# A change to a kernel

A Trainium2 kernel in raw Bass. Each change is traced through the code before it is run; then its result is given, and at the end why.

## The inputs

From the reference program:

~~~python
kernel_name = 'mk_gnn_resnorm_d1_gnn_r32_ce6c53'
~~~

The reference program's inputs, by name, type and shape:

~~~text
x: float32 [3125, 128]
src: int32 [53125]
dst: int32 [53125]
edge_attr_64: float32 [53125, 64]
L0_gnn_u: float32 [1, 4]
L0_gnn_W1: float32 [192, 128]
L0_gnn_b1: float32 [128]
L0_gnn_g1: float32 [128]
L0_gnn_be1: float32 [128]
L0_gnn_W2: float32 [256, 256]
L0_gnn_b2: float32 [256]
L0_gnn_g2: float32 [256]
L0_gnn_be2: float32 [256]
L0_gnn_Wl: float32 [256, 128]
L0_gnn_bl: float32 [128]
~~~

## The kernel

This version passes the check below. Parts that the changes do not touch are left out, as marked.

~~~python
from contextlib import ExitStack
import concourse.bass as bass
from concourse import mybir
F32 = mybir.dt.float32
BF16 = mybir.dt.bfloat16
I32 = mybir.dt.int32
ALU = mybir.AluOpType
ACT = mybir.ActivationFunctionType
AX_X = mybir.AxisListType.X
P = 128
EPS = 1e-5
TINY = 1e-20
TILES = 4
GROUP = TILES * P
U = 4
KEEP = 3
WIN = 64
BEYOND = 64
WIDE = 256
def gnn_kernel(nc, x, src, dst, ea, W1, b1, g1, be1, W2, b2, g2, be2, Wl, bl, out):
    N, F = x.shape
    E, FE = ea.shape
    H2 = W2.shape[1] // P
    NT = 25
    PN = N // NT
    NG = (E + GROUP - 1) // GROUP
    NI = NG // U
    assert F == P and FE * 2 == P and NT * PN == N and NG == NI * U and H2 == 2
    LAST = E - (NG - 1) * GROUP
    LP = LAST // TILES
    LR = LAST - LP * TILES
    PAD = N
    YROWS = 25 * P
    NB = (N + WIDE) // WIDE
    NAGG = NB * WIDE
    assert NAGG >= N + WIN and NI % 2 == 0
    CH = 4 * PN
    CHUNKS = [(c, min(CH, N - c)) for c in range(0, N, CH)]
    NC = len(CHUNKS)
    DVE_MEAN = 2
    DVE_RELU = 6
    BATCH = [(t, min(4, NT - t)) for t in range(0, NT, 4)]
    DVE_NORM = [int(3 <= b < len(BATCH) - 1) for b in range(len(BATCH))]
    POOL_Z = list(range(1, len(BATCH) - 1))
    XLOADS = [BATCH[0:1], BATCH[1:2], BATCH[2:4], BATCH[4:]]
    YSAVES = [BATCH[0:2], BATCH[2:4], BATCH[4:6], BATCH[6:]]
    ytab = nc.dram_tensor("ytab", (YROWS, F), F32, kind="Internal").ap()
    h2x_dram = nc.dram_tensor("h2x_dram", (NT, P, H2 * PN), F32, kind="Internal").ap()
    spill = nc.dram_tensor("spill", (NI, P, TILES * F), F32, kind="Internal").ap()
    rc_dram = nc.dram_tensor("rc_dram", (N,), F32, kind="Internal").ap()
    hot_dram = nc.dram_tensor("hot_dram", (NI, P, U * TILES * WIN), BF16, kind="Internal").ap()
    ctx = ExitStack()
    with ctx:
        def sb(name, shape, dt=F32):
            return ctx.enter_context(nc.sbuf_tensor(name, shape, dt))
        def pb(name, shape):
            return ctx.enter_context(nc.psum_tensor(name, shape, F32))
        def sem(name):
            return ctx.enter_context(nc.semaphore(name))
        GF = TILES * F
# ... lines 61 to 74 left out
        srci = sb("srci", [P, TILES, NG], I32)
# ... lines 76 to 88 left out
        RCN = NI // 2 - 5
        RCP = (N - 1) // RCN // 8 * 8
        XTP = NT // RCN
        NODEIN = 16 * ((H2 + 1) * (RCN + 1) + 3 + 3 * H2)
        TAB = 16 * (len(YSAVES) + 1)
        ghot = work2[:, :, :].rearrange("p q w -> p (q w)")
        wsum = srci[:, :, :].rearrange("p j g -> p (j g)").bitcast(F32)[:, 0:U * WIN].rearrange(
            "p (q w) -> p q w", q=U)
        giota = hotb[:, :, :].rearrange("p q w -> p (q w)").bitcast(F32)
        at = NI * KEEP * GF
        def tail(n):
            nonlocal at
            at -= n
            return res[:, at:at + n]
# ... lines 103 to 114 left out
        def head(n):
            nonlocal near
            near += n
            return res[:, near - n:near]
# ... lines 119 to 135 left out
        mv2 = head(2 * H2)
        assert H2 * N + NT * F + (H2 + H2 + 1) * P <= 9 * KEEP * GF and near <= (NI - 3) * KEEP * GF
        w2x = agg[:, 0:H2 * P]
        h2x = agg[:, H2 * P:H2 * P + H2 * PN]
        assert NT == NI - 1 and all((i + 1) * KEEP * GF <= NI * KEEP * GF - N + i * PN for i in range(NT))
        psT = [pb(f"psT{i}", [P, 512]) for i in range(2)]
        psH = [pb(f"psH{i}", [P, GF]) for i in range(2)]
        psC = [pb(f"psC{i}", [P, GF]) for i in range(2)]
        psS = pb("psS", [P, 512])
        psX = pb("psX", [P, 512])
        psA = [psH[0], psH[1], psC[0], psC[1]]
        negu = psX[:, 0:F].unsqueeze(1).broadcast_to([P, TILES, F])
        BANK = [psT[0], psT[1], psS] + psA
        s_x = [sem(f"x_loaded{k}") for k in range(len(XLOADS))]
# ... lines 150 to 157 left out
        s_dv = sem("dve_chain")
        s_rowf = sem("rows_as_float")
        s_rowt = sem("rows_turned")
        s_idx = sem("indices_ready")
        s_xps = sem("x_turned_psum")
        s_xt = sem("xt_ready")
        s_yps = sem("y_psum")
        s_ysb = sem("y_ready")
        s_zr = sem("zeros_ready")
        s_tab = sem("table_written")
        x_ps = sem("w2_x_psum")
        x_out = sem("w2_x_copied")
        x_saved = sem("w2_x_saved")
        ea_loaded = [sem(f"ea_loaded{i}") for i in range(2)]
        ea_turned = sem("ea_turned")
        eat_ready = sem("eat_ready")
        prod_ready = sem("ea_product_ready")
        gathered = [sem(f"gathered{i}") for i in range(U)]
        h_ready = sem("h_ready")
        sq_ready = sem("sq_ready")
        h_summed = sem("h_summed")
        sq_summed = sem("sq_summed")
        s_folded = sem("sums_folded")
        spilled = sem("spilled")
        hotb_ready = sem("hotb_ready")
        cnt_ps = sem("cnt_psum_ready")
        cnt_added = sem("cnt_added")
        s_set = sem("memory_preset")
        s_bn1 = sem("bn1_chain")
        s_sqrt1 = sem("bn1_sqrt")
        s_uin = sem("diag_u_ready")
        s_ups = sem("u_spread")
        reload = sem("group_back")
        slot_passed = sem("slot_passed")
        hot_saved = sem("hot_saved")
        hot_back = [sem(f"hot_back{i}") for i in range(2)]
        sums_over = sem("sums_over")
# ... lines 195 to 227 left out
        s_z = sem("z_ready")
# ... lines 229 to 240 left out
        def c(i, n=1):
            return col[:, i:i + n]
        def resg(i, q):
            return res[:, bass.ds((i * KEEP + q) * GF, GF)]
        def slot(i, q):
            return resg(i, q) if q < KEEP else away
        def sq_fold(k):
            return sq[:, 0, k * F:(k + 1) * F]
        def tiles(g):
            return g.rearrange("p (j f) -> p j f", j=TILES)
        def first(i, q, back_by):
            return isinstance(i, int) and U * i + q < back_by
        def normalise(act, b, zv, zov):
            t0, n = BATCH[b]
            act.wait_ge(s_ln, b + 1)
            for t in range(t0, t0 + n - DVE_NORM[b]):
                act.activation(zov[:, t, :], zv[:, t, :], ACT.Identity, bias=nm3[0:PN, t:t + 1],
                               scale=rs3[0:PN, t:t + 1]).then_inc(s_zo, 1)
        def counts_out(q):
            q.dma_start(cntc[0:PN, :], cnt[0:1, 0:N]).then_inc(s_cc, 16)
        def counts_to_dram(q):
            q.wait_ge(s_rc, 2)
            q.dma_start(rc_dram.rearrange("(p t) -> p t", t=NT), cntc[0:PN, :]).then_inc(s_rcd, 16)
        def counts_back(q, k):
            q.dma_start(cnt[:, bass.ds(k * RCP, RCP)], rc_dram[bass.ds(k * RCP, RCP)].partition_broadcast(P)
                        ).then_inc(s_rcb, 16)
        def last_counts_back(q):
            q.dma_start(cnt[:, RCN * RCP:N], rc_dram[RCN * RCP:N].partition_broadcast(P)).then_inc(s_rcb, 16)
        def invert_counts(dve):
            dve.wait_ge(s_cc, 16)
            dve.tensor_scalar(cntc[0:PN, :], cntc[0:PN, :], 1.0, None, ALU.max).then_inc(s_rc, 1)
            dve.wait_ge(s_rc, 1)
            dve.reciprocal(cntc[0:PN, :], cntc[0:PN, :]).then_inc(s_rc, 1)
        def general(dve, resg):
# ... lines 275 to 283 left out
            dve.tensor_tensor(loc[:, :, :], loc[:, :, :],
                              psT[0][:, 0:NG].unsqueeze(1).broadcast_to([P, TILES, NG]), ALU.add).then_inc(g_iota, 1)
            with dve.Fori(0, NI) as i:
                for q in range(U):
# ... lines 288 to 294 left out
                    with dve.Fori(0, NB) as b:
# ... lines 296 to 300 left out
                        dve.wait_ge(g_hot, NB * g + b + 1)
                        dve.tensor_scalar(now, now, float(WIDE), None, ALU.add).then_inc(g_iota, 1)
                        dve.wait_ge(g_summed, NB * g + b + 1)
                        a = agg[:, bass.ds(b * WIDE, WIDE)]
                        n = cnt[:, bass.ds(b * WIDE, WIDE)]
                        dve.tensor_tensor(a, a, psH[0][:, 0:WIDE], ALU.add)
                        dve.tensor_tensor(n, n, psH[1][:, 0:WIDE], ALU.add).then_inc(g_added, 1)
                        dve.wait_ge(g_added, NB * g + b + 1)
            none = res[:, NI * KEEP * GF - NAGG:NI * KEEP * GF]
# ... lines 310 to 319 left out
        def _(sp):
            def load_lists():
                sp.wait_ge(s_rowset, 1)
                for r, d in ((srow, src), (drow, dst)):
                    sp.dma_start(r[0:NG - 1, :].bitcast(I32),
                                  d[0:(NG - 1) * GROUP].rearrange("(g e) -> g e", e=GROUP)).then_inc(s_rows, 16)
                    sp.dma_start(r[NG - 1:NG, 0:LAST].bitcast(I32),
                                  d[(NG - 1) * GROUP:E].rearrange("(g e) -> g e", g=1)).then_inc(s_rows, 16)
# ... lines 328 to 350 left out
            def load_ea(i, q):
                if not first(i, q, 2):
                    sp.wait_ge(ea_turned, U * i + q - 1)
                s = ea_loaded[q % 2]
                sp.dma_start(ear[:, q % 2, :],
                             ea[bass.ds((i * U + q) * GROUP, GROUP), :].rearrange(
                                 "(p j) f -> p (j f)", j=TILES)).then_inc(s, 16)
# ... lines 358 to 381 left out
            sp.dma_start(ear[LP + 1:P, 1, :],
                         zr[n1:n1 + n2].rearrange("(p f) -> p f", f=TILES * FE)).then_inc(s, 16)
            sp.wait_ge(spilled, 16 * NI)
            sp.wait_ge(hot_saved, 16 * NI)
            sp.wait_ge(s_folded, 3)
            wide = sp.value_load(rowi[0:1, 0:1], min_val=0, max_val=N)
            def load_hot(i, par):
                sp.dma_start((hotb, hotb2)[par][:, :, :].rearrange("p q w -> p (q w)"),
                             hot_dram[bass.ds(i, 1), :, :].rearrange("a p w -> (a p) w")
                             ).then_inc(hot_back[par], 16)
            def load_back(i):
                sp.wait_ge(m_ready, U * i + 1)
                sp.sem_inc(slot_passed, 1)
                sp.wait_ge(reload, 16 * (i + 1))
                sp.sem_inc(slot_passed, 1)
                sp.dma_start(resg(i, 0), spill[bass.ds(i + 1, 1), :, :].rearrange("a p f -> (a p) f")
                             ).then_inc(reload, 16)
            h2v = h2.rearrange("p (h t c) -> p h t c", h=H2, t=NT)
            xnv2 = xn[0:PN, :].rearrange("p (t f) -> p t f", t=NT)
            def load_nodes(k, half):
                for h in range(H2 if half == 0 else 0):
                    sp.dma_start(h2v[:, h, bass.ds(k * XTP, XTP), :],
                                 h2x_dram[bass.ds(k * XTP, XTP), :, h * PN:(h + 1) * PN].rearrange("t p c -> p t c")
                                 ).then_inc(s_nodein, 16)
                if half == 1:
                    sp.dma_start(xnv2[:, bass.ds(k * XTP, XTP), :],
                                 x[bass.ds(k * XTP * PN, XTP * PN), :].rearrange("(t p) f -> p t f", p=PN)
                                 ).then_inc(s_nodein, 16)
                    counts_back(sp, k)
            def load_rest():
                last_counts_back(sp)
                for h in range(H2):
                    sp.dma_start(h2v[:, h, RCN * XTP:NT, :],
                                 h2x_dram[RCN * XTP:NT, :, h * PN:(h + 1) * PN].rearrange("t p c -> p t c")
                                 ).then_inc(s_nodein, 16)
                sp.dma_start(xnv2[:, RCN * XTP:NT, :],
                             x[RCN * XTP * PN:N, :].rearrange("(t p) f -> p t f", p=PN)).then_inc(s_nodein, 16)
            def load_weights():
                sp.dma_start(w2, W2[F:2 * F, :]).then_inc(s_nodein, 16)
                sp.dma_start(wl.rearrange("p (k c) -> p k c", k=H2), Wl.rearrange("(k p) c -> p k c", k=H2)
                             ).then_inc(s_nodein, 16)
                sp.dma_start(blr[0:PN, :], bl.partition_broadcast(PN)).then_inc(s_nodein, 16)
            with sp.If(wide < WIN):
                load_hot(0, 0)
                sp.dma_start(back, spill[0, :, :]).then_inc(reload, 16)
# ... lines 427 to 430 left out
                def load_step(i, par):
                    sp.wait_ge(hotf_ready, U * (i - 1))
                    sp.sem_inc(slot_passed, 1)
                    load_hot(i, par)
                    load_back(i - 1)
# ... lines 436 to 438 left out
                sp.wait_ge(s_rcd, 16)
                with sp.Fori(2, 5) as k:
                    for par in range(2):
                        load_step(2 * k + par, par)
                load_weights()
                with sp.Fori(5, NI // 2) as k:
                    for par in range(2):
                        load_step(2 * k + par, par)
                        load_nodes(k - 5, par)
                load_rest()
            with sp.Else():
                sp.dma_start(back, spill[0, :, :]).then_inc(g_back, 16)
                with sp.Fori(1, NI) as i:
                    sp.wait_ge(g_m, U * i)
                    sp.sem_inc(slot_passed, 1)
                    sp.dma_start(back, spill[bass.ds(i, 1), :, :].rearrange("a p f -> (a p) f")
                                 ).then_inc(g_back, 16)
                sp.wait_ge(g_m, NG)
# ... lines 457 to 459 left out
                sp.wait_ge(s_rcd, 16)
                with sp.Fori(0, RCN) as k:
                    for half in range(2):
                        load_nodes(k, half)
# ... lines 464 to 475 left out
        def _(pool):
            pool.memset(srow.bitcast(I32), PAD)
            pool.memset(drow.bitcast(I32), PAD).then_inc(s_rowset, 1)
            pool.memset(ident[:, :], 0.0).then_inc(s_pool, 1)
            pool.wait_ge(s_pool, 1)
            pool.affine_select(out=ident[:, :], in_=ident[:, :], compare_op=ALU.not_equal, fill=1.0, base=0,
                               pattern=[[-1, P]], channel_multiplier=1).then_inc(s_ident, 1)
            pool.memset(zeros, 0.0).then_inc(s_zr, 1)
            pool.iota(iota[:, :], [[1, WIN]], base=0, channel_multiplier=0,
                      allow_small_or_imprecise_dtypes=True)
            pool.memset(onesb[:, :], 1.0)
            pool.memset(ones[:, :], 1.0)
            pool.memset(epsc[:, :], EPS)
            pool.memset(cnt[:, :], 0.0)
            pool.drain().then_inc(s_set, 1)
            pool.wait_ge(s_tab, TAB)
            pool.wait_ge(s_idx, 1)
            def gather(i, q):
                g = U * i + q
                if g >= U:
                    pool.wait_ge(h_ready, g - U + 1)
                if q == KEEP and i:
                    pool.wait_ge(spilled, 16 * i)
                    pool.wait_ge(sq_ready, g - U + 1)
                    pool.wait_ge(h_summed, g - U + 1)
                if i == NI - 1 and q == 0:
                    pool.wait_ge(x_ps, NT)
                rows = res[:, (i * KEEP + q) * GF:(i * KEEP + q + 1) * GF] if q < KEEP else away
                for j in range(TILES):
                    pool.indirect_dma_start(
                        rows[:, j * F:(j + 1) * F], None, ytab,
                        bass.IndirectOffsetOnAxis(ap=srci[:, j, g:g + 1], axis=0)
                    ).then_inc(gathered[q], 16)
            for i in range(NI):
                for q in range(U):
                    gather(i, q)
            def add_window(i, q):
                g = U * i + q
                base = nc.values_load(basei[0:1, bass.ds(g, 1)], engines=(mybir.EngineType.Pool,), min_val=0,
                                      max_val=N, skip_runtime_bounds_check_because="dst holds node numbers")
                pool.wait_ge(wsum_ready, g + 1)
                if not first(i, q, 1):
                    pool.wait_ge(agg_added, g)
                w = agg[:, bass.ds(base, WIN)]
                pool.tensor_tensor(w, w, wsum[:, q, :], ALU.add).then_inc(agg_added, 1)
            wide = pool.value_load(rowi[0:1, 0:1], min_val=0, max_val=N)
            pool.wait_ge(agg_set, 2)
            pool.tensor_scalar(agg[:, :], agg[:, :], c(C_U), -1.0, ALU.mult, ALU.mult).then_inc(agg_set, 1)
            pool.wait_ge(agg_set, 3)
            with pool.If(wide < WIN):
                for i in range(2):
                    for q in range(U):
                        add_window(i, q)
                with pool.Fori(1, NI // 2) as k:
                    for i in (2 * k, 2 * k + 1):
                        for q in range(U):
# ... lines 532 to 541 left out
            for t in range(NT):
                rows = xn[0:PN, t * F:(t + 1) * F]
                last = pool.tensor_tensor(rows, rows, blr[0:PN, :], ALU.add)
            last.then_inc(s_bl, 1)
            pool.wait_ge(s_bl, 2)
            for b in POOL_Z:
                t0, n = BATCH[b]
                zb = z[0:PN, t0 * F:(t0 + n) * F]
                pool.wait_ge(s_relu, b + 1)
                pool.tensor_tensor(zb, zb, xn[0:PN, t0 * F:(t0 + n) * F], ALU.add).then_inc(s_z, 1)
        @block.tensor
        def _(pe):
            pe.wait_ge(s_ident, 1)
            def turn_lists():
                pe.wait_ge(s_rowf, 2)
                for k, r in enumerate((srowf, drowf)):
                    rv = r[0:NG, :].rearrange("g (p j) -> g j p", j=TILES)
                    for j in range(TILES):
                        last = pe.transpose((psS, psX)[k][:, j * NG:(j + 1) * NG], rv[:, j, :], ident[0:NG, 0:NG])
                    last.then_inc(s_rowt, 1)
                pe.transpose(psT[0][0:1, 0:NG], rowst[0:NG, 0:1], ident[0:NG, 0:NG])
                pe.transpose(psT[1][0:1, 0:NG], rowst[0:NG, 2:3], ident[0:NG, 0:NG]).then_inc(s_rowt, 1)
            xv = xn0[0:PN, :].rearrange("p (t f) -> p t f", t=NT)
            xtv = xt0.rearrange("f (p t) -> f t p", t=NT)
            def turn_x(b):
                t0, n = BATCH[b]
                pe.wait_ge(s_x[next(k for k, part in enumerate(XLOADS) if BATCH[b] in part)], 16)
                if b >= 2:
                    pe.wait_ge(s_xt, b - 1)
                for t in range(n):
                    last = pe.transpose(psC[b % 2][:, t * PN:(t + 1) * PN], xv[:, t0 + t, :], ident[0:PN, 0:PN])
                last.then_inc(s_xps, 1)
            LISTS = len(BATCH) - 1
            turn_x(0)
            for b, (t0, n) in enumerate(BATCH):
                if b + 1 < len(BATCH):
                    turn_x(b + 1)
                pe.wait_ge(s_xt, b + 1)
                if b == 0:
                    pe.wait_ge(s_wsgn, 1)
                if b == LISTS:
                    turn_lists()
                if b >= 2:
                    pe.wait_ge(s_ysb, b - 1)
                for t in range(n):
                    last = pe.matmul(psH[b % 2][0:PN, t * F:(t + 1) * F], xtv[:, t0 + t, :], w1x[:, :],
                                     start=True, stop=True)
                last.then_inc(s_yps, 1)
            pe.wait_ge(s_idx, 1)
            pe.wait_ge(s_set, 1)
            pe.wait_ge(s_wsgn, 2)
            def product(i, q):
                g = U * i + q
                pe.wait_ge(ea_loaded[q % 2], 16 * (2 * i + q // 2 + 1) if not (isinstance(i, int) and g == NG - 1)
                           else 16 * (2 * i + q // 2 + 4))
                if not first(i, q, 2):
                    pe.wait_ge(eat_ready, g - 1)
                for b in range(2):
                    last = pe.transpose(psT[q % 2][:, b * P:(b + 1) * P], ear[:, q % 2, b * P:(b + 1) * P], ident[:, :])
                last.then_inc(ea_turned, 1)
                pe.wait_ge(eat_ready, g + 1)
                if not first(i, q, 2):
                    pe.wait_ge(h_ready, g - 1)
                for b in range(2):
                    last = pe.matmul(psH[q % 2][:, b * 2 * F:(b + 1) * 2 * F], eat[:, q % 2, b * P:(b + 1) * P],
                                     w1e[:, :, :].rearrange("p a f -> p (a f)"), start=True, stop=True)
                last.then_inc(prod_ready, 1)
            def counts(i, q):
                g = U * i + q
                pe.wait_ge(hotb_ready, g + 1)
                if not first(i, q, 2):
                    pe.wait_ge(cnt_added, g - 1)
                for j in range(TILES):
                    last = pe.matmul(psC[q % 2][:, 0:WIN], onesb[:, :], hotb[:, q, j * WIN:(j + 1) * WIN],
                                     start=(j == 0), stop=(j == TILES - 1))
                last.then_inc(cnt_ps, 1)
            def x_product(i):
                pe.wait_ge(cnt_added, U * i + 1)
                for h in range(H2):
                    last = pe.matmul(psC[0][:, h * PN:(h + 1) * PN], w2x[:, h * P:(h + 1) * P],
                                     xt0[:, bass.ds(i * PN, PN)], start=True, stop=True)
                last.then_inc(x_ps, 1)
            def edge_step(i):
                turned_out = not (isinstance(i, int) and i == NI - 1)
                for q in range(U):
                    product(i, q)
                    if q == 2 and turned_out:
                        pe.wait_ge(x_out, i + 1)
                    counts(i, q)
                    if q == 1 and turned_out:
                        x_product(i)
            edge_step(0)
            with pe.Fori(1, NI - 1) as i:
                edge_step(i)
            edge_step(NI - 1)
            for k in range(2):
                pe.wait_ge(s_folded, k + 1)
                last = pe.matmul(psT[0][:, k:k + 1], sq_fold(k), ones[:, :], start=True, stop=True)
            last.then_inc(s_folded, 1)
            pe.wait_ge(s_uin, 1)
            pe.matmul(psX[:, 0:F], work[:, 3, F:2 * F], work[:, 3, 0:F], start=True, stop=True).then_inc(s_ups, 1)
            wide = pe.value_load(rowi[0:1, 0:1], min_val=0, max_val=N)
            def window_sum(i, q):
                g = U * i + q
                pe.wait_ge(m_ready, g + 1)
                pe.wait_ge(hotf_ready, g + 1)
                if not first(i, q, 4):
                    pe.wait_ge(wsum_ready, g - 3)
                for j in range(TILES):
                    n = min(WIN + BEYOND, (TILES - j) * WIN)
                    last = pe.matmul(psA[q][:, 0:n], mx[:, q, j * F:(j + 1) * F], hotf[:, q, j * WIN:j * WIN + n],
                                     start=(j == 0), stop=(j == TILES - 1))
                last.then_inc(summed, 1)
            pe.wait_ge(cnt_added, NG)
            with pe.If(wide < WIN):
                for q in range(U):
                    window_sum(0, q)
                with pe.Fori(1, NI) as i:
                    for q in range(U):
                        window_sum(i, q)
            with pe.Else():
                pe.wait_ge(g_base, 1)
                pe.matmul(psT[0][:, 0:NG], work[0:1, 3, F:2 * F], work[0:1, 2, 0:NG], start=True,
                          stop=True).then_inc(g_base, 1)
                with pe.Fori(0, NG) as g:
                    with pe.Fori(0, NB) as b:
                        pe.wait_ge(g_m, g + 1)
                        pe.wait_ge(g_hot, NB * g + b + 1)
                        for j in range(TILES):
                            pe.matmul(psH[0][:, 0:WIDE], mx[:, 0, j * F:(j + 1) * F], ghot[:, j * WIDE:(j + 1) * WIDE],
                                      start=(j == 0), stop=(j == TILES - 1))
                        for j in range(TILES):
                            last = pe.matmul(psH[1][:, 0:WIDE], work[:, 3, F:2 * F],
                                             ghot[:, j * WIDE:(j + 1) * WIDE], start=(j == 0), stop=(j == TILES - 1))
                        last.then_inc(g_summed, 1)
            pe.wait_ge(s_w2s, 1)
            for h in range(H2):
                last = pe.matmul(psX[:, 2 * F + h:2 * F + h + 1], w2[:, h * P:(h + 1) * P], c(C_U), start=True,
                                 stop=True)
            last.then_inc(s_w2s, 1)
# ... lines 682 to 700 left out
                    for h in range(H2):
                        n0 = h * N + (t0 + t) * PN
                        last = pe.matmul(o, h2r[:, n0:n0 + PN], wl[:, h * F:(h + 1) * F], start=(h == 0),
                                         stop=(h == H2 - 1))
                last.then_inc(s_ops, 1)
        @block.scalar
        def _(act):
            act.dma_start(w1x[:, :], W1[0:F, :]).then_inc(s_w1x, 16)
            act.dma_start(gbc, g1.partition_broadcast(P)).then_inc(s_w1x, 16)
            for b, (t, n) in enumerate(BATCH):
                act.wait_ge(s_yps, b + 1)
                act.activation(ysb[0:PN, t * F:(t + n) * F], psH[b % 2][0:PN, 0:n * F], ACT.Copy).then_inc(s_ysb, 1)
            def turned(i, q):
                g = U * i + q
                act.wait_ge(ea_turned, g + 1)
                if not first(i, q, 2):
                    act.wait_ge(prod_ready, g - 1)
                act.activation(eat[:, q % 2, :], psT[q % 2][:, 0:2 * P], ACT.Copy).then_inc(eat_ready, 1)
            def squares(i, q):
                g = U * i + q
                act.wait_ge(h_ready, g + 1)
                if q == KEEP:
                    act.dma_start(spill[bass.ds(i, 1), :, :].rearrange("a p f -> (a p) f"), away).then_inc(spilled, 16)
                elif q == KEEP - 1:
                    act.wait_ge(hotb_ready, U * i + U)
                    act.dma_start(hot_dram[bass.ds(i, 1), :, :].rearrange("a p w -> (a p) w"),
                                  hotb[:, :, :].rearrange("p q w -> p (q w)")).then_inc(hot_saved, 16)
                if not first(i, q, 2):
                    act.wait_ge(sq_summed, g - 1)
                act.activation(sq[:, q % 2, :], slot(i, q), ACT.Square).then_inc(sq_ready, 1)
            def x_product_out(i):
                act.wait_ge(x_ps, i + 1)
                if not (isinstance(i, int) and i == 0):
                    act.wait_ge(x_saved, 16 * i)
                act.activation(h2x, psC[0][:, 0:H2 * PN], ACT.Copy).then_inc(x_out, 1)
                act.wait_ge(x_out, i + 1)
                act.dma_start(h2x_dram[bass.ds(i, 1), :, :].rearrange("a p c -> (a p) c"), h2x).then_inc(x_saved, 16)
            def edge_step(i):
                for q in range(U):
                    if q < U - 1:
                        turned(i, q + 1)
                    elif not (isinstance(i, int) and i == NI - 1):
                        turned(i + 1, 0)
                    squares(i, q)
                    if q == 1 and not (isinstance(i, int) and i == NI - 1):
                        x_product_out(i)
            act.wait_ge(s_idx, 1)
            turned(0, 0)
            edge_step(0)
            act.wait_ge(s_tab, TAB)
            with act.Fori(1, NI - 1) as i:
                edge_step(i)
            edge_step(NI - 1)
            act.wait_ge(s_bn1, 4)
            act.activation(c(C_SD), c(C_V), ACT.Sqrt).then_inc(s_sqrt1, 1)
            wide = act.value_load(rowi[0:1, 0:1], min_val=0, max_val=N)
            def hot_rows(i, q, par, uses):
                g = U * i + q
                if q == 0:
                    act.wait_ge(hot_back[par], 16 * uses)
                if not first(i, q, 4):
                    act.wait_ge(summed, g - 3)
                act.activation(hotf[:, q, :], (hotb, hotb2)[par][:, q, :], ACT.Copy).then_inc(hotf_ready, 1)
            def window_out(i, q):
                g = U * i + q
                act.wait_ge(summed, g + 1)
                if not first(i, q, 4):
                    act.wait_ge(agg_added, g - 3)
                act.activation(wsum[:, q, :], psA[q][:, 0:WIN], ACT.Copy).then_inc(wsum_ready, 1)
            def spread_step(i, par, uses):
                for q in range(U):
                    hot_rows(i, q, par, uses)
                    if q >= 2:
                        window_out(i, q - 2)
                    elif not (isinstance(i, int) and i == 0):
                        window_out(i - 1, q + 2)
            act.wait_ge(prod_ready, NG)
            with act.If(wide < WIN):
                for par in range(2):
                    spread_step(par, par, 1)
                with act.Fori(1, NI // 2) as k:
                    for par in range(2):
                        spread_step(2 * k + par, par, k + 1)
# ... lines 784 to 800 left out
            def relu(n):
                c0, cw = CHUNKS[n]
                for h in range(H2 if n >= DVE_RELU else 1):
                    act.activation(h2r[:, h * N + c0:h * N + c0 + cw], h2[:, h * N + c0:h * N + c0 + cw], ACT.Relu,
                                   bias=colh[:, 12 + h:13 + h], scale=colh[:, 10 + h:11 + h]).then_inc(s_h2r, 1)
# ... lines 806 to 815 left out
        def _(dve):
            chain = [0]
            def link(ins):
                chain[0] += 1
                ins.then_inc(s_dv, 1)
                dve.wait_ge(s_dv, chain[0])
            dve.memset(w1e[:, :, :], 0.0).then_inc(s_w, 1)
            dve.wait_ge(s_w1x, 32)
            link(dve.tensor_scalar(sgn, gbc, 0.0, 2.0, ALU.is_ge, ALU.mult))
            link(dve.tensor_scalar(sgn, sgn, -1.0, None, ALU.add))
            dve.tensor_tensor(w1x[:, :], w1x[:, :], sgn, ALU.mult).then_inc(s_wsgn, 1)
            xtv = xt0.rearrange("f (p t) -> f t p", t=NT)
            def turned_x(b):
                t0, n = BATCH[b]
                dve.wait_ge(s_xps, b + 1)
                dve.tensor_copy(xtv[:, t0:t0 + n, :], psC[b % 2][:, 0:n * PN].rearrange("f (t p) -> f t p", t=n)
                                ).then_inc(s_xt, 1)
# ... lines 833 to 835 left out
            dve.tensor_copy(srowf[0:NG, :], srow[0:NG, :].bitcast(I32))
            link(dve.tensor_copy(drowf[0:NG, :], drow[0:NG, :].bitcast(I32)))
            turned_x(2)
            dve.tensor_reduce(rowst[0:NG, 0:1], drowf[0:NG, :], AX_X, ALU.min)
            turned_x(3)
            link(dve.tensor_reduce(rowst[0:NG, 1:2], drowf[0:NG, :], AX_X, ALU.max))
            turned_x(4)
            dve.tensor_scalar(drowf[0:NG, :], drowf[0:NG, :], rowst[0:NG, 0:1], None, ALU.subtract).then_inc(s_rowf, 1)
# ... lines 844 to 846 left out
            dve.wait_ge(s_rowt, 3)
            link(dve.tensor_copy(srci[:, :, :].rearrange("p j g -> p (j g)"), psS[:, 0:TILES * NG]))
            dve.wait_ge(s_cols, 16 * 6)
            for a in range(2):
                last = dve.tensor_tensor(w1e[:, a, :], w1e[:, a, :], sgn, ALU.mult)
            last.then_inc(s_wsgn, 1)
            dve.tensor_copy(loc[:, :, :].rearrange("p j g -> p (j g)"), psX[:, 0:TILES * NG])
            link(dve.tensor_reduce(rowc[0:1, 0:1], psT[1][0:1, 0:NG], AX_X, ALU.max))
            dve.tensor_copy(rowi[0:1, 0:1], rowc[0:1, 0:1])
            link(dve.tensor_copy(basei[0:1, :], psT[0][0:1, 0:NG]))
            dve.memset(col[:, C_M:C_M + 1], 0.0).then_inc(s_idx, 1)
            def onehot_b(i, q):
                g = U * i + q
                if not first(i, q, 4):
                    dve.wait_ge(cnt_ps, g - 3)
                    dve.wait_ge(hot_saved, 16 * i)
                dve.tensor_tensor(hotb[:, q, :].rearrange("p (j w) -> p j w", j=TILES),
                                  iota[:, :].unsqueeze(1).broadcast_to([P, TILES, WIN]),
                                  loc[:, :, bass.ds(g, 1)].broadcast_to([P, TILES, WIN]), ALU.is_equal).then_inc(hotb_ready, 1)
            def add_counts(i, q):
                g = U * i + q
                base = dve.value_load(basei[0:1, bass.ds(g, 1)], min_val=0, max_val=N)
                dve.wait_ge(cnt_ps, g + 1)
                if not first(i, q, 1):
                    dve.wait_ge(cnt_added, g)
                w = cnt[:, bass.ds(base, WIN)]
                dve.tensor_tensor(w, w, psC[q % 2][:, 0:WIN], ALU.add).then_inc(cnt_added, 1)
            def make_h(i, q):
                g = U * i + q
                dve.wait_ge(prod_ready, g + 1)
                dve.wait_ge(gathered[q], 64 * (i + 1))
                dve.tensor_tensor(slot(i, q), psH[q % 2][:, :], slot(i, q), ALU.add).then_inc(h_ready, 1)
            def sum_h(i, q):
                g = U * i + q
                dve.wait_ge(h_ready, g + 1)
                if not first(i, q, 1):
                    dve.wait_ge(h_summed, g)
                dve.tensor_tensor(psS[:, :], slot(i, q), psS[:, :], ALU.add).then_inc(h_summed, 1)
            def sum_sq(i, q):
                g = U * i + q
                dve.wait_ge(sq_ready, g + 1)
                if not first(i, q, 1):
                    dve.wait_ge(sq_summed, g)
                dve.tensor_tensor(psX[:, :], sq[:, q % 2, :], psX[:, :], ALU.add).then_inc(sq_summed, 1)
            def fold(k, ps):
                dve.tensor_reduce(sq_fold(k), ps[:, :].rearrange("p (j f) -> p f j", j=TILES), AX_X, ALU.add
                                  ).then_inc(s_folded, 1)
            def edge_step(i):
                for q in range(U):
                    make_h(i, q)
                    if q < U - 1:
                        onehot_b(i, q + 1)
                    elif not (isinstance(i, int) and i == NI - 1):
                        onehot_b(i + 1, 0)
                    sum_h(i, q)
                    add_counts(i, q)
                    if isinstance(i, int) and U * i + q == NG - 1:
                        dve.wait_ge(h_summed, NG)
                        dve.wait_ge(sq_summed, NG - 1)
                        fold(0, psS)
                    sum_sq(i, q)
            dve.wait_ge(s_set, 1)
            dve.wait_ge(s_idx, 1)
            link(dve.tensor_scalar(c(C_AG), c(C_G), 0.0, 2.0, ALU.is_ge, ALU.mult))
            link(dve.tensor_scalar(c(C_AG), c(C_AG), -1.0, None, ALU.add))
            link(dve.tensor_tensor(c(C_B1), c(C_B1), c(C_AG), ALU.mult))
            link(dve.tensor_tensor(c(C_AG), c(C_G), c(C_AG), ALU.mult))
            link(dve.tensor_scalar(c(C_AG), c(C_AG), TINY, None, ALU.max))
            link(dve.reciprocal(c(C_T), c(C_AG)))
            link(dve.tensor_tensor(c(C_T), c(C_T), c(C_BE), ALU.mult))
            onehot_b(0, 0)
            dve.memset(psS[:, :], 0.0)
            dve.memset(psX[:, :], 0.0)
            edge_step(0)
            with dve.Fori(1, NI - 1) as i:
                edge_step(i)
            edge_step(NI - 1)
            def mark_edgeless(half):
                if half == 0:
                    dve.wait_ge(x_saved, 16 * NT)
                cut = slice(half * NAGG // 2, (half + 1) * NAGG // 2)
                dve.tensor_scalar(agg[:, cut], cnt[:, cut], 0.0, None, ALU.is_equal).then_inc(agg_set, 1)
            dve.wait_ge(cnt_added, NG)
            dve.wait_ge(sq_summed, NG)
            fold(1, psX)
            mark_edgeless(0)
            def bn(ins):
                bnc[0] += 1
                ins.then_inc(s_bn1, 1)
                dve.wait_ge(s_bn1, bnc[0])
            bnc = [0]
# ... lines 938 to 940 left out
            bn(dve.tensor_tensor(c(C_V), c(C_Q), c(C_V), ALU.subtract))
            bn(dve.tensor_scalar(c(C_V), c(C_V), 0.0, EPS, ALU.max, ALU.add))
            bn(dve.tensor_tensor(c(C_M), c(C_M), c(C_B1), ALU.add))
            bn(dve.tensor_tensor(c(C_M), c(C_B1), c(C_M), ALU.subtract))
            dve.wait_ge(s_sqrt1, 1)
            bn(dve.scalar_tensor_tensor(out=c(C_U), in0=c(C_T), scalar=c(C_SD), in1=c(C_M), op0=ALU.mult,
                                        op1=ALU.add))
            dve.wait_ge(spilled, 16 * NI)
            dve.tensor_scalar(work[:, 3, 0:F], ident[:, :], c(C_U), -1.0, ALU.mult, ALU.mult)
            dve.memset(work[:, 3, F:2 * F], 1.0).then_inc(s_uin, 1)
# ... lines 951 to 954 left out
            def maxes(i, q):
                g = U * i + q
                if not first(i, q, 4):
                    dve.wait_ge(summed, g - 3)
                if q < KEEP:
                    hin = resg(i, q)
                else:
                    dve.wait_ge(reload, 16 * (i + 1))
                    hin = back if isinstance(i, int) and i == 0 else resg(i - 1, 0)
                dve.tensor_tensor(tiles(mx[:, q, :]), tiles(hin), negu, ALU.max).then_inc(m_ready, 1)
            def sum_step(i):
                for q in range(U):
                    maxes(i, q)
            wide = dve.value_load(rowi[0:1, 0:1], min_val=0, max_val=N)
            with dve.If(wide < WIN):
                sum_step(0)
                sum_step(1)
                invert_counts(dve)
                with dve.Fori(2, NI) as i:
                    sum_step(i)
            with dve.Else():
                general(dve, resg)
            dve.wait_ge(s_nodein, NODEIN)
# ... lines 978 to 984 left out
            for n, (c0, cw) in enumerate(CHUNKS):
                for h in range(H2):
                    k = H2 * n + h
                    dve.wait_ge(s_h2ps, k + 1)
                    hc = h2[:, h * N + c0:h * N + c0 + cw]
                    dve.tensor_tensor(hc, BANK[k % len(BANK)][:, 0:cw], hc, ALU.add).then_inc(s_h2, 1)
                dve.wait_ge(s_h2, H2 * n + 1)
                dve.bn_stats(bsv[:, n, :], h2[:, c0:c0 + cw]).then_inc(s_h2st, 1)
            dve.wait_ge(s_w2s, 2)
            dve.tensor_tensor(k2[:, 4:6], k2[:, 4:6], psX[:, 2 * F:2 * F + H2], ALU.add)
            dve.wait_ge(s_h2st, NC)
            dve.bn_aggr(mv2[:, 0:2], bs2)
            dve.wait_ge(s_sm2, 2 * NC)
            link(dve.tensor_reduce(mv2[:, 2:4], sm2.rearrange("p (k n) -> p k n", k=2), AX_X, ALU.add))
            link(dve.tensor_scalar(mv2[:, 2:4], mv2[:, 2:4], 1.0 / N, None, ALU.mult))
            link(dve.tensor_tensor(colh[:, 6:7], mv2[:, 2:3], mv2[:, 2:3], ALU.mult))
            bn2 = [0]
            def b2n(ins):
                bn2[0] += 1
                ins.then_inc(s_bn2, 1)
                dve.wait_ge(s_bn2, bn2[0])
            mvv = mv2.rearrange("p (h k) -> p h k", k=2)
            b2n(dve.tensor_tensor(mv2[:, 3:4], mv2[:, 3:4], colh[:, 6:7], ALU.subtract))
            b2n(dve.tensor_scalar(colh[:, 6:8], mvv[:, :, 1], 0.0, EPS, ALU.max, ALU.add))
            b2n(dve.tensor_tensor(colh[:, 14:16], mvv[:, :, 0], k2[:, 4:6], ALU.add))
            link(dve.tensor_tensor(colh[:, 14:16], k2[:, 4:6], colh[:, 14:16], ALU.subtract))
# ... lines 1011 to 1034 left out
            def out_max(b):
                t0, n = BATCH[b]
                dve.wait_ge(s_ops, b + 1)
                dve.tensor_tensor(zv[:, t0:t0 + n, :],
                                  BANK[b % 4][0:PN, 0:n * F].rearrange("p (t f) -> p t f", t=n),
                                  nbl[0:PN, :].unsqueeze(1).broadcast_to([PN, n, F]), ALU.max).then_inc(s_relu, 1)
                if b not in POOL_Z:
                    zb = z[0:PN, t0 * F:(t0 + n) * F]
                    dve.wait_ge(s_relu, b + 1)
                    dve.tensor_tensor(zb, zb, xn[0:PN, t0 * F:(t0 + n) * F], ALU.add).then_inc(s_zd, 1)
            def row_stats(b):
                t0, n = BATCH[b]
                if b in POOL_Z:
                    dve.wait_ge(s_z, POOL_Z.index(b) + 1)
                else:
                    dve.wait_ge(s_zd, b + 1 - sum(k < b for k in POOL_Z))
                for t in range(t0, t0 + n):
                    ins = dve.bn_stats(b3[:, t, :], zv[:, t, :])
                ins.then_inc(s_rst, 1)
            def join_stats(b):
                t0, n = BATCH[b]
                dve.wait_ge(s_rst, b + 1)
                for t in range(t0, t0 + n):
                    ins = dve.bn_aggr(m3[:, t, :], b3[:, t, :])
                ins.then_inc(s_rag, 1)
            def rstd(b):
                t0, n = BATCH[b]
                dve.wait_ge(s_sqrt3, b + 1)
                dve.reciprocal(rs3[0:PN, t0:t0 + n], rs3[0:PN, t0:t0 + n]).then_inc(s_rs, 1)
            def shift(b):
                t0, n = BATCH[b]
                dve.wait_ge(s_rs, b + 1)
                dve.scalar_tensor_tensor(out=nm3[0:PN, t0:t0 + n], in0=m3[:, t0:t0 + n, 0], scalar=-1.0,
                                         in1=rs3[0:PN, t0:t0 + n], op0=ALU.mult, op1=ALU.mult).then_inc(s_ln, 1)
            zov = zo[0:PN, :].rearrange("p (t f) -> p t f", t=NT)
            def norm_last(b):
                t = sum(BATCH[b]) - 1
                if DVE_NORM[b]:
                    dve.wait_ge(s_ln, b + 1)
                    dve.tensor_scalar(zov[:, t, :], zv[:, t, :], rs3[0:PN, t:t + 1], nm3[0:PN, t:t + 1], ALU.mult,
                                      ALU.add).then_inc(s_zod, 1)
            dve.wait_ge(s_bl, 2)
            NBT = len(BATCH)
# ... lines 1078 to 1085 left out
_INS = ['x', 'src', 'dst', 'edge_attr_64', 'L0_gnn_W1', 'L0_gnn_b1', 'L0_gnn_g1', 'L0_gnn_be1', 'L0_gnn_W2',
        'L0_gnn_b2', 'L0_gnn_g2', 'L0_gnn_be2', 'L0_gnn_Wl', 'L0_gnn_bl']
def kernel(**inputs):
# ... lines 1089 to 1093 left out
    for name in _INS:
        a = np.ascontiguousarray(inputs[name])
        arrays[f"in_{name}"] = a
        args.append(nc.dram_tensor(f"in_{name}", a.shape, mybir.dt.from_np(a.dtype), kind="ExternalInput").ap())
    shape = inputs['x'].shape
    args.append(nc.dram_tensor("out_dram", shape, F32, kind="ExternalOutput").ap())
# ... lines 1100 to 1103 left out
~~~

## The check

Each version is built for the chip and then run in the instruction-level simulator with its race detector on. The run must end, and the outputs must be finite and agree with the reference within bounds. A version can fail by a data race, a semaphore race, a deadlock, NaN or inf, wrong values, a read of memory that it has not written, or a refusal by the build. The simulator fills memory that was never written with NaN and refuses most reads of bytes that still belong to an earlier tile.

## Change 1, to the kernel above

~~~diff
--- before.py
+++ after.py
@@ -173,7 +173,7 @@
         eat_ready = sem("eat_ready")
         prod_ready = sem("ea_product_ready")
         gathered = [sem(f"gathered{i}") for i in range(U)]
-        h_ready = sem("h_ready")
+        z_ready = sem("z_ready_in_slot")
         sq_ready = sem("sq_ready")
         h_summed = sem("h_summed")
         sq_summed = sem("sq_summed")
@@ -493,18 +493,13 @@
             def gather(i, q):
                 g = U * i + q
                 if g >= U:
-                    pool.wait_ge(h_ready, g - U + 1)
-                if q == KEEP and i:
-                    pool.wait_ge(spilled, 16 * i)
-                    pool.wait_ge(sq_ready, g - U + 1)
                     pool.wait_ge(h_summed, g - U + 1)
-                if i == NI - 1 and q == 0:
-                    pool.wait_ge(x_ps, NT)
+                pool.wait_ge(z_ready, g + 1)
                 rows = res[:, (i * KEEP + q) * GF:(i * KEEP + q + 1) * GF] if q < KEEP else away
                 for j in range(TILES):
                     pool.indirect_dma_start(
                         rows[:, j * F:(j + 1) * F], None, ytab,
-                        bass.IndirectOffsetOnAxis(ap=srci[:, j, g:g + 1], axis=0)
+                        bass.IndirectOffsetOnAxis(ap=srci[:, j, g:g + 1], axis=0), compute_op=ALU.add
                     ).then_inc(gathered[q], 16)
             for i in range(NI):
                 for q in range(U):
@@ -601,7 +596,7 @@
                 last.then_inc(ea_turned, 1)
                 pe.wait_ge(eat_ready, g + 1)
                 if not first(i, q, 2):
-                    pe.wait_ge(h_ready, g - 1)
+                    pe.wait_ge(z_ready, g - 1)
                 for b in range(2):
                     last = pe.matmul(psH[q % 2][:, b * 2 * F:(b + 1) * 2 * F], eat[:, q % 2, b * P:(b + 1) * P],
                                      w1e[:, :, :].rearrange("p a f -> p (a f)"), start=True, stop=True)
@@ -716,9 +711,20 @@
                 if not first(i, q, 2):
                     act.wait_ge(prod_ready, g - 1)
                 act.activation(eat[:, q % 2, :], psT[q % 2][:, 0:2 * P], ACT.Copy).then_inc(eat_ready, 1)
+            def part(i, q):
+                g = U * i + q
+                act.wait_ge(prod_ready, g + 1)
+                if q == KEEP and not (isinstance(i, int) and i == 0):
+                    act.wait_ge(spilled, 16 * i)
+                    act.wait_ge(sq_ready, g - U + 1)
+                    act.wait_ge(h_summed, g - U + 1)
+                if isinstance(i, int) and i == NI - 1 and q == 0:
+                    act.wait_ge(x_ps, NT)
+                act.sem_inc(slot_passed, 1)
+                act.activation(slot(i, q), psH[q % 2][:, :], ACT.Copy).then_inc(z_ready, 1)
             def squares(i, q):
                 g = U * i + q
-                act.wait_ge(h_ready, g + 1)
+                act.wait_ge(gathered[q], 64 * (i + 1))
                 if q == KEEP:
                     act.dma_start(spill[bass.ds(i, 1), :, :].rearrange("a p f -> (a p) f"), away).then_inc(spilled, 16)
                 elif q == KEEP - 1:
@@ -727,6 +733,7 @@
                                   hotb[:, :, :].rearrange("p q w -> p (q w)")).then_inc(hot_saved, 16)
                 if not first(i, q, 2):
                     act.wait_ge(sq_summed, g - 1)
+                act.sem_inc(slot_passed, 1)
                 act.activation(sq[:, q % 2, :], slot(i, q), ACT.Square).then_inc(sq_ready, 1)
             def x_product_out(i):
                 act.wait_ge(x_ps, i + 1)
@@ -736,16 +743,24 @@
                 act.wait_ge(x_out, i + 1)
                 act.dma_start(h2x_dram[bass.ds(i, 1), :, :].rearrange("a p c -> (a p) c"), h2x).then_inc(x_saved, 16)
             def edge_step(i):
+                over = isinstance(i, int) and i == NI - 1
                 for q in range(U):
-                    if q < U - 1:
-                        turned(i, q + 1)
-                    elif not (isinstance(i, int) and i == NI - 1):
-                        turned(i + 1, 0)
+                    if q + 3 < U:
+                        turned(i, q + 3)
+                    elif not over:
+                        turned(i + 1, q + 3 - U)
+                    if q + 2 < U:
+                        part(i, q + 2)
+                    elif not over:
+                        part(i + 1, q + 2 - U)
                     squares(i, q)
                     if q == 1 and not (isinstance(i, int) and i == NI - 1):
                         x_product_out(i)
             act.wait_ge(s_idx, 1)
-            turned(0, 0)
+            for q in range(3):
+                turned(0, q)
+                if q < 2:
+                    part(0, q)
             edge_step(0)
             act.wait_ge(s_tab, TAB)
             with act.Fori(1, NI - 1) as i:
@@ -871,14 +886,9 @@
                     dve.wait_ge(cnt_added, g)
                 w = cnt[:, bass.ds(base, WIN)]
                 dve.tensor_tensor(w, w, psC[q % 2][:, 0:WIN], ALU.add).then_inc(cnt_added, 1)
-            def make_h(i, q):
-                g = U * i + q
-                dve.wait_ge(prod_ready, g + 1)
+            def sum_h(i, q):
+                g = U * i + q
                 dve.wait_ge(gathered[q], 64 * (i + 1))
-                dve.tensor_tensor(slot(i, q), psH[q % 2][:, :], slot(i, q), ALU.add).then_inc(h_ready, 1)
-            def sum_h(i, q):
-                g = U * i + q
-                dve.wait_ge(h_ready, g + 1)
                 if not first(i, q, 1):
                     dve.wait_ge(h_summed, g)
                 dve.tensor_tensor(psS[:, :], slot(i, q), psS[:, :], ALU.add).then_inc(h_summed, 1)
@@ -893,13 +903,12 @@
                                   ).then_inc(s_folded, 1)
             def edge_step(i):
                 for q in range(U):
-                    make_h(i, q)
                     if q < U - 1:
                         onehot_b(i, q + 1)
                     elif not (isinstance(i, int) and i == NI - 1):
                         onehot_b(i + 1, 0)
+                    add_counts(i, q)
                     sum_h(i, q)
-                    add_counts(i, q)
                     if isinstance(i, int) and U * i + q == NG - 1:
                         dve.wait_ge(h_summed, NG)
                         dve.wait_ge(sq_summed, NG - 1)
~~~

### Trace

1. The hunks, in the diff's order.
- Semaphore `h_ready` goes; `z_ready` ("z_ready_in_slot") comes. `s_z` holds the name "z_ready", so the two names differ.
- Pool `gather`: the waits on `h_ready`, `spilled`, `sq_ready` and `x_ps` go. Waits on `h_summed` and `z_ready` stand there now, and the indirect DMA gets `compute_op=ALU.add`.
- PE `product`: the guard on psH[q%2] becomes `z_ready, g - 1`.
- ACT: new `part` copies psH[q%2] to `slot(i, q)`. `squares` waits on `gathered[q]`. `slot_passed` increments are added.
- ACT `edge_step`: `turned` runs three groups ahead and `part` two ahead. The prologue does turned 0, part 0, turned 1, part 1, turned 2.
- DVE: `make_h` goes, `sum_h` waits on `gathered[q]`, and `add_counts` moves before `sum_h`.

2. Is the accumulating gather legal? It is issued from Pool with F32 on both sides. The Trainium skill's page on DMA says that accumulation during a DMA is for SWDGE (GpSimd) only, and this one is issued there. It also warns that an accumulate beside another access of the same bytes loses data. The four DMAs of a group write disjoint columns `rows[:, j*F:(j+1)*F]`. The slot is written first by `part(g)`, whose completion raises `z_ready` to g+1, and Pool waits for g+1. The first bytes read are therefore the ACT copy.

3. Are the `gathered[q]` waits exact? Group g adds 4*16 = 64. The next use of the same semaphore is group g+4. Pool needs `h_summed` >= g+1 for it, so DVE's wait for g has passed. It also needs `z_ready` >= g+5, from `part(g+4)`. ACT issues that just before `squares(g+2)`, after `squares(g)` has passed its wait. With g=4: wait 128 on gathered[0], and the next increments need part(8), issued before squares(6). No foreign increment can fill either wait.

4. Can `away` be overwritten while in use? `part(i, 3)` waits for `spilled` 16*i, `sq_ready` g-3 and `h_summed` g-3. For i=1, g=7: 16, 4, 4, meaning that spill 0, square 3 and sum 3 are over. Those waits stand in front of the ACT write, and the gather follows through `z_ready`. The removed Pool waits are thus carried across.

5. Is the `x_ps` wait lost at the last group? `part(25, 0)` is reached from the Fori body as `part(i + 1, 0)` with a symbolic i, so the `isinstance` test is false and no `x_ps` wait is emitted. In the trip i=24, however, `x_product_out(24)` at q=1 does `act.wait_ge(x_ps, i + 1)`, which is 25 = NT. `part(25, 0)` comes at q=2 on the same engine. The missing wait is covered there.

6. Banks: `product(g)` writes psH[g%2] after `z_ready` >= g-1, so part(g-2) has read it. psT[g%2] is rewritten after `eat_ready` >= g-1, so turned(g-2) is over. `eat` is rewritten after `prod_ready` >= g-1. ACT and PE hold different banks at any time.

7. Start, by hand. ACT: turned(0,0) waits `ea_turned` 1; part(0,0) waits `prod_ready` 1; turned(0,1) waits `ea_turned` 2; part(0,1) waits `prod_ready` 2; turned(0,2) waits `ea_turned` 3.
PE: product(0,0) reaches ea_turned=1 and, after eat_ready 1, prod_ready=1. counts(0,0) has `hotb_ready` 1 from `onehot_b(0, 0)`. product(0,1) gives ea_turned=2 and prod_ready=2. counts(0,1) needs `hotb_ready` 2, which DVE gives at once at q=0.
x_product(0) needs `cnt_added` 1; DVE does `add_counts(0,0)` before the blocking `sum_h(0,0)`, so it arrives. Then product(0,2): ea_turned=3, eat_ready 3 from turned(0,2), `z_ready` 1 is there, prod_ready=3.

8. What does PE do next? Within q=2 it has
`if q == 2 and turned_out: pe.wait_ge(x_out, i + 1)`
in front of `counts(i, q)`. For i=0 it waits for `x_out` >= 1. product(0,3), whose last transpose would raise `ea_turned` to 4, comes only after this wait in PE's stream.

9. Who raises `x_out`? Only ACT's `x_product_out(0)`, which edge_step(0) calls at q=1 after `squares(0, 1)`. ACT enters edge_step(0) at q=0: `q + 3 < U` is 3 < 4, true, so `turned(0, 3)` is issued first. It begins with `act.wait_ge(ea_turned, g + 1)`, g=3, hence 4. At this moment `ea_turned` stands at 3.
ACT therefore waits for product(0,3) on PE, and PE waits at q=2 for `x_out` 1, which lies later in ACT's stream.

10. Does any other increment open the cycle? `ea_turned` is raised only in `product`, once per group; `x_out` only in `x_product_out`. SP, Pool and DVE raise neither in the printed lines. In the old order, `turned(0, 3)` stood at q=2, after `x_product_out(0)` at q=1, so the wait was met. The move from `q + 1` to `q + 3` puts it before. The cycle does not depend on timing.

11. What of the rest? Pool issues gather(0,0) and gather(0,1) once `s_tab` is met, with z_ready at 2, then stops at z_ready 3: part(0,2) stands behind turned(0,3). DVE finishes sum_h(0,0), then passes onehot_b(0,2) and add_counts(0,1), finishes sum_h(0,1) once it has waited for sq_ready 1 in sum_sq(0,0); sq_ready 1 also never comes, so DVE stops there. All engines are at rest before any output is written.

12. Could a fault come earlier? part(0,0) writes res[:, 0:512] earlier than the old gather, which waited for `s_tab`. The setup buffers named through `tail` are taken from the end of `res`; the `head` ones are partly left out, so an overlap is not shown. The remaining `general` and `kernel` lines do not touch this. A race there is only possible, while the ACT and PE cycle is met on every schedule in the first edge step. The forecast is a hang.

Verdict before the run: it deadlocks (chance of passing: 3 in 100).

### Result

The version failed with a data race.

~~~text
RaceCondition: Single-core race (core 0)
READ(psS) without proper synchronization with prior op WRITE(psS) which is DVE instruction #34, but this READ is only synchronized with DVE instructions through #33.
Prior Instruction I-3320 : DVE Memset out=[dt.float32@psS_set:[[512, 128], [1, 512]]] mode=Const constant=0 
Current Instruction I-3339 : DVE TensorTensor wait:S[gathered0]>=64 out=[dt.float32@psS_set:[[512, 128], [1, 512]]] in=[dt.float32@res_set:[[39936, 128], [1, 512]], dt.float32@psS_set:[[512, 128], [1, 512]]] op=AluOpType.add  update:S[h_summed]++1
~~~

## Trying a fix

The message: I-3339, `sum_h(0, 0)`, reads psS ordered only through DVE #33, while the memset I-3320 is #34. It waits for `gathered0` >= 64, which Pool and ACT reach without that memset. `make_h` and the `h_ready` wait, now deleted, ordered it. The memset of psX lacks an order before `sum_sq(0, 0)` likewise. One `link` on the second memset covers both.

Steps 8 to 10 hold behind this race. A wider cycle exists: `turned` of group k+3 needs `counts` of k+2, hence `onehot_b` of k+2, which DVE issues after `sum_sq` of k, hence `squares` of k, placed behind that `turned`. So ACT must issue `squares` first, and `x_product_out` at q=0, before `turned(i, 3)`.

~~~diff
--- before.py
+++ after.py
@@ -746,4 +746,7 @@
                 over = isinstance(i, int) and i == NI - 1
                 for q in range(U):
+                    squares(i, q)
+                    if q == 0 and not over:
+                        x_product_out(i)
                     if q + 3 < U:
                         turned(i, q + 3)
@@ -754,7 +757,4 @@
                     elif not over:
                         part(i + 1, q + 2 - U)
-                    squares(i, q)
-                    if q == 1 and not (isinstance(i, int) and i == NI - 1):
-                        x_product_out(i)
             act.wait_ge(s_idx, 1)
             for q in range(3):
@@ -926,5 +926,5 @@
             onehot_b(0, 0)
             dve.memset(psS[:, :], 0.0)
-            dve.memset(psX[:, :], 0.0)
+            link(dve.memset(psX[:, :], 0.0))
             edge_step(0)
             with dve.Fori(1, NI - 1) as i:
~~~

The link waits for the completion of the second memset, which follows the first on DVE. With `squares` of group k first, DVE can pass `sum_sq` of k and release `counts` of k+2. `x_product_out(i)` at q=0 needs only `add_counts(i, 0)`, which precedes the blocking `sum_h`, and it still precedes `part(25, 0)`. The main risk is an overlap of early `part` writes with a left-out buffer; passing is likely. Chance of passing: 79 in 100.

The patched version passed the check.

The run confirms that both memsets are ordered and that no wait in the edge loop is left unmet; the patched version was not run on a chip. The ACT hunks were not tested apart from the link. The sentence that the memset of psX lacks an order "likewise" is false: `squares(0, 0)` stands behind `turned(0, 2)`, whose `ea_turned` 3 comes from PE after `counts(0, 1)` and hence after `onehot_b(0, 1)`, a DVE instruction later than both memsets, so `sq_ready` 1 already orders that memset before `sum_sq(0, 0)`. Only the memset of psS needed the link. "Needs only `add_counts(i, 0)`" is false: in PE's order `x_product(i)` also follows `product(i, 1)` and `counts(i, 1)`, hence `onehot_b(i, 1)`. The patch cures the fault, but `turned` and `part` now wait behind one more `squares`.

## Why change 1 failed

The rule that decides the case is in the message: a read must be synchronized with the earlier write, also where both are DVE instructions. Before the change, `sum_h` waited for `h_ready` 1 from `make_h(0, 0)`, a later DVE instruction, and so covered both memsets.

Moving `add_counts(0, 0)` forward does not replace that wait. Its `cnt_ps` 1 comes from PE behind `hotb_ready` 1, which `onehot_b(0, 0)` raises just before the memsets.

The second rule: each engine issues its waits in program order, so ACT may not wait for a PE step that itself needs a signal from later in ACT's stream.

The Trainium skill's VectorE page agrees that a same-engine read-after-write is unsafe without a semaphore, but measured one intervening DVE operation as enough. Here the psX memset, `onehot_b(0, 1)` and `add_counts(0, 0)` intervene, so on a chip likely only the checker objects to this pair (not run).

The trace in hindsight. No step asked who orders `dve.memset(psS[:, :], 0.0)` before the first `sum_h`. Step 1 noted "`make_h` goes" and step 4 followed only the waits removed from Pool. Listing the removed `dve.wait_ge(h_ready, g + 1)` and tracing `gathered[0]` and `cnt_ps` back would have shown that neither reaches the memset.

Step 11 let DVE finish `sum_h(0,0)` unexamined, and is also wrong in itself. DVE stops in `sum_sq(0, 0)` at `sq_ready` 1, before `onehot_b(0, 2)`, `add_counts(0, 1)` and `sum_h(0, 1)`.

The cycle of steps 8 to 10 holds on a recount, though no run showed it as a hang. The first `sum_h` itself waits only for the first gather, the waits ahead of it in DVE's stream are met, and so it executes before all engines are at rest, which is why the race was reported first. Step 12 looked for an earlier fault only in `res` and missed this one, so its forecast of a hang was wrong. Moving `x_product_out` alone would not have been enough: `turned(0, 3)` also waits, through `counts(0, 2)` and `onehot_b(0, 2)`, for `squares(0, 0)` behind it. The patched version moves both.

To carry over. When a change deletes an instruction whose semaphore some engine, its own included, later waited on, list every earlier write of the deleted instruction's engine which the wait also covered, such as a PSUM preset, and trace each replacement wait back to see whether it still reaches that write.
